# A change to a kernel

A Trainium2 kernel in raw Bass. Each change is traced through the code before it is run; then its result is given, and at the end why.

## The inputs

The reference program's inputs, by name, type and shape:

~~~text
x: float32 [100000, 16]
src: int32 [50000]
dst: int32 [50000]
edge_attr_2: float32 [50000, 2]
edge_attr_8: float32 [50000, 8]
edge_weight: float32 [50000]
node_vec1: float32 [100000, 1]
L0_gnn_weight: float32 [16]
L0_gnn_self_loop_weight: float32 []
L1_gnn_weight: float32 [4, 4, 16, 16]
L2_gnn_ln_g_n: float32 [16]
L2_gnn_ln_b_n: float32 [16]
L2_gnn_We_n: float32 [8, 128]
L2_gnn_be_n: float32 [128]
L2_gnn_Wr_n: float32 [16, 8]
L2_gnn_b_n: float32 [8]
L2_gnn_ln_g_r: float32 [16]
L2_gnn_ln_b_r: float32 [16]
L2_gnn_We_r: float32 [8, 128]
L2_gnn_be_r: float32 [128]
L2_gnn_Wr_r: float32 [16, 8]
L2_gnn_b_r: float32 [8]
L3_gnn_W_msg_tp: float32 [16, 8, 16]
L3_gnn_W_msg_lin: float32 [16, 16]
L3_gnn_W_upd_tp: float32 [16, 16, 16]
L3_gnn_W_upd_lin: float32 [16, 16]
~~~

## The kernel

This version passes the check below. Parts that the changes do not touch are left out, as marked.

~~~python
import concourse.bass as bass
from concourse import mybir
from contextlib import ExitStack
P = 128
N, E, D = 100000, 50000, 16
COLS = 784
NPAD = P * COLS
BC = 16
NB = COLS // BC
BW = BC * D
ROWS = 3
JB = 17
NBS = ROWS * JB
JW = JB * 28
CH = 112
NCH = COLS // CH
CW = CH * D
PER = CH // BC
FULL = N // COLS
LAST = N - FULL * COLS
WIDE = FULL // 16 * 16
ET = E // P
REST = E - ET * P
EC = 392
VS, GS = 14, 28
NAT = ET + 1
T = 440
G = 8
GROUPS = T // G
RING = 4
FD, FS = 21, 13
D_EW, D_SRC, D_LO, D_HI, D_REV, D_FWD = 0, 1, 2, 3, 4, 12
S_FWD, S_UV, S_DST, S_LO, S_HI = 0, 8, 10, 11, 12
T2 = 8
A9 = T2 + 1
HALF = 8
ZW = T
BLANKS = 20
EPS = 1e-5
class Steps:
    def __init__(self, eng, sem):
        self.eng, self.sem, self.k = eng, sem, 0
    def did(self, instruction):
        self.k += 1
        instruction.then_inc(self.sem, 1)
    def settle(self):
        self.eng.wait_ge(self.sem, self.k)
def build_gnn(nc, x_in, src_in, dst_in, attr2_in, attr8_in, attr8_rev_in, ew_in, w0_in, slw_in, w1_in,
# ... lines 49 to 52 left out
    ALU, ACT, AX = mybir.AluOpType, mybir.ActivationFunctionType, mybir.AxisListType
    NORM_MSG = float((D * T2) ** -0.5)
    NORM_UPD = float((D * D) ** -0.5)
    NORM_LIN = float(D ** -0.5)
    ctx = ExitStack()
    with ctx:
        def sb(name, shape, dt=f32):
            return ctx.enter_context(nc.sbuf_tensor(name, shape, dt))
        def sem(name):
            return ctx.enter_context(nc.semaphore(name))
        table = nc.dram_tensor("table", (NPAD, D), f32)
        rec_by = [nc.dram_tensor("edges_by_dst", (P * T, FD), f32),
                  nc.dram_tensor("edges_by_src", (P * T, FS), f32)]
        scan = [nc.dram_tensor(f"scan{s}", (P, T * BW), f32) for s in range(2)]
        scan_by_column = nc.dram_tensor("scan_by_column", (P, T * BW), f32)
# ... lines 68 to 70 left out
        natS = sb("natS", [P, NAT * FS])
        work = sb("work", [P, 9216])
        ident = sb("ident", [P, P])
# ... lines 74 to 83 left out
        small = sb("small", [P, 5 * CH])
        at_hi = [sb(f"at_hi{p}", [P, G * BC]) for p in range(2)]
        hats = [sb(f"hats{p}", [P, G * 8]) for p in range(2)]
        rowmask = sb("rowmask", [P, 8])
        eps = sb("eps", [P, 1])
# ... lines 89 to 102 left out
        def stage(words, dt=f32):
            nonlocal at
            at += words
            ap = x[:, at - words:at]
            return ap.bitcast(dt) if dt != f32 else ap
# ... lines 108 to 111 left out
        OH = h[:, 0:NBS * EC // 2].bitcast(bf16).rearrange("p (j u) -> p j u", j=NBS)
        JG = NBS * GS
# ... lines 114 to 130 left out
        sq = [work[:, (1 + i) * CW:(2 + i) * CW] for i in range(2)]
        nat_at = 0
        def late(words):
            nonlocal nat_at
            nat_at += words
            return natD[:, nat_at - words:nat_at]
# ... lines 137 to 143 left out
        basis = late(G * D)
        prod = late(2048)
        rootT = late(4 * P)
        rootH = late(2 * P)
        W4 = W1
        uA = prod[:, 0:CW]
        assert nat_at <= NAT * FD, nat_at
        sq2 = work[:, 3 * CW:4 * CW]
        small2 = natS[:, 4096:4096 + 4 * CH]
        outer, outerT = prod[:, 1024:1536], prod[:, 1536:2048]
        wide = [natS[:, i * 1024:(i + 1) * 1024] for i in range(4)]
        def sums_at(c, j):
            if c % 2:
                return work[:, 2048 + j * BW:2048 + (j + 1) * BW]
            o = 2048 + j * BW if j < 4 else nat_at - (PER - j) * BW
            return natD[:, o:o + BW]
        siluT, tC = work[:, 4096:4096 + CW], work[:, 4096 + CW:4096 + 2 * CW]
        tD = work[:, 0:CW]
        halves = [prod[:, i * 512:(i + 1) * 512] for i in range(4)]
        in_natS = [natS[:, i * 2048:(i + 1) * 2048] for i in range(2)]
        accs = [[prod, work[:, 6144:8192]], in_natS, in_natS, [work[:, 7168:9216], in_natS[1]]]
        psK = ctx.enter_context(nc.psum_tensor("psK", [P, 2048], f32))
        psX = ctx.enter_context(nc.psum_tensor("psX", [P, 2048], f32))
        psT = psX[:, 0:512]
        psP = [psX[:, 512:1024], psX[:, 1024:1536]]
        psR = psX[:, 1536:2048]
        product_at = psP + [psK[:, 0:512], psK[:, 512:1024]]
        raw = [psR[:, 256 + i * P:256 + (i + 1) * P] for i in range(2)]
        psQ = [psX[:, 0:1024], psX[:, 1024:2048]]
        pre = [ps[:, :].rearrange("p (b c) -> p b c", c=512)[:, 0:ROWS, 0:JW] for ps in (psX, psK)]
        mixb = psK[:, 0:CW]
        means = [psX[:, i * CH:(i + 1) * CH] for i in range(2)]
        sdevs = [psX[:, 512 + i * 512:512 + i * 512 + CH] for i in range(2)]
        masks = sem("masks")
        blanks = sem("blanks")
        cleared = sem("cleared")
        ids_in = sem("ids_in")
        attrs_in = sem("attrs_in")
        small_in = sem("small_in")
        weights = sem("weights")
        x_in_sem = sem("x_in")
        unstaged = sem("unstaged")
# ... lines 186 to 199 left out
        dve_step = sem("dve_step")
        names = ("taken", "outer", "bandT", "bandS", "prod", "used", "preact", "silu", "hats", "hatsraw",
                 "abs", "lo", "spread", "summed", "run")
        lacks = [("outer", "bandT", "bandS", "prod", "used", "preact", "silu", "hats", "hatsraw"),
                 ("taken", "preact", "silu"),
                 ("taken", "outer", "preact", "silu", "hats", "hatsraw"),
                 ("taken", "outer", "hats", "hatsraw")]
        ed = [{n: sem(f"e{l}_{n}") for n in names if n not in lacks[l]} for l in range(4)]
        gath = [sem(f"gath{k}") for k in range(RING)]
        rec_in = [sem(f"rec{k}") for k in range(RING)]
        run_out = [sem(f"out{p}") for p in range(2)]
        nnames = ("load0", "load1", "scaled", "mixed", "relu", "took", "center", "square", "varsum", "sdev", "norm",
                  "floor", "center2", "square2", "varsum2", "store")
        lacks = [("load0", "load1", "scaled", "mixed", "relu", "took", "floor", "center2", "square2", "varsum2"),
                 ("floor", "center2", "square2", "varsum2"), ("scaled", "mixed", "varsum"),
                 ("scaled", "mixed", "relu", "floor", "center2", "square2", "varsum2")]
        nd = [{n: sem(f"n{l}_{n}") for n in nnames if n not in lacks[l]} for l in range(4)]
        unames = ("load0", "load1", "filled", "emptied", "prod", "used", "half", "preact", "silu", "resid", "done")
        up = {n: sem(f"u_{n}") for n in unames}
        root_s = {n: sem(f"r_{n}") for n in ("rows", "rowsS", "sums", "added")}
        def v3(ap, f=D):
            return ap.rearrange("p (u f) -> p u f", f=f)
        def node_rows(t):
            return t.ap().rearrange("(p c) f -> p (c f)", p=P)
        def slots(s):
            return rec_by[s].ap().rearrange("(p t) f -> p (t f)", p=P)
        def at_chunk(t, c):
            return t[:, c * CW:(c + 1) * CW]
        FIELDS = [FD, FS]
        ORDER = [0, 1, 0, 1]
        LO, HI, ROW = [D_LO, S_LO], [D_HI, S_HI], [D_SRC, S_DST]
        def field(l, k, f, n=1):
            F = FIELDS[ORDER[l]]
            return v3(rec[k][:, 0:G * F], F)[:, :, f:f + n]
        def turns(g, n):
            return g // n + 1
        def past(l, k, n):
            return l * ((GROUPS - k + n - 1) // n)
        def fetched(l, g):
            return 16 * (past(l, g % RING, RING) + turns(g, RING))
        def gathered(l, g):
            return 16 * G * (past(l, g % RING, RING) + turns(g, RING))
        def kept_runs(l, g):
            return 16 * (past(l, g % 2, 2) + turns(g, 2))
        MASKS = 12
        CLEARED = 12
        IDS = 16 * 4
        ATTRS = 16 * 8
        SMALL = 16 * 2
        WEIGHTS = 16 * (2 + 8 * 13)
        LATE = 16 * 9
        NATIVE = 16 * NAT
        def last_run(c):
            return max(GROUPS - 2, (T - 1 - (NB - PER * (c + 1))) // G)
        def landed_run(c):
            return (T - 1 - (NB - PER * (c + 1))) // G
        TWOS = COLS // 8 - GROUPS
        def root_block(g):
            return (2 * g, 2) if g < TWOS else (g + TWOS, 1)
        QUADS = CH // 4
        DEEP = 4
        LAG = DEEP - 1
        PARTS = [(0, 4), (4, 3), (7, 4), (11, 3)]
        def bank_S(c, j):
            return 8 * c + j
        def bank_U(c, j):
            return 8 * c + 4 + j
        def products(q):
            return (wide[q % DEEP].rearrange("p (u k i) -> p u k i", k=D, i=D),
                    halves[q % DEEP].rearrange("p (u k i) -> p u k i", k=D, i=D // 2))
        block = ctx.enter_context(nc.Block())
        @block.sync
        def _(sp):
            def load(o, i, signal):
                sp.dma_start(o, i).then_inc(signal, 16)
            sp.wait_ge(cleared, CLEARED)
            with nc.allow_non_contiguous_dma(reason="the last column of edges and small weights"):
# ... lines 277 to 284 left out
                def empty(s):
                    w = BLANKS * FIELDS[s]
                    sp.dma_start(slots(s).rearrange("p (k w) -> p k w", w=w),
                                 blank[s][:, None, :].to_broadcast([P, T // BLANKS, w]))\
                        .then_inc(zeroed[s], 16)
# ... lines 290 to 316 left out
                for l in range(4):
                    s, e = ORDER[l], ed[l]
                    F = FIELDS[s]
                    def fetch(g):
                        sp.dma_start(rec[g % RING][:, 0:G * F], slots(s)[:, g * (G * F):(g + 1) * (G * F)])\
                            .then_inc(rec_in[g % RING], 16)
                    def keep_run(g):
                        sp.wait_ge(e["run"], G * g + G)
                        to = scan_by_column if l == 3 else scan[l % 2]
                        sp.dma_start(to.ap()[:, g * (G * BW):(g + 1) * (G * BW)], accs[l][g % 2])\
                            .then_inc(run_out[g % 2], 16)
# ... lines 328 to 341 left out
                    def runs_out(g):
                        for q in (g - 1, g):
                            sp.wait_ge(run_out[q % 2], kept_runs(l, q))
                    def last_tiles(c):
                        return [sp.value_load(last[s][0:1, bass.ds(j + c * PER, 1)], min_val=0, max_val=T - 1)
                                for j in range(PER)]
# ... lines 348 to 382 left out
        def _(pool):
            pool.memset(ident[:, :], 0.0).then_inc(masks, 1)
            pool.memset(lower[:, :], 1.0).then_inc(masks, 1)
            pool.memset(rowmask[:, :], 1.0).then_inc(masks, 1)
            pool.memset(padmask[:, :], 1.0).then_inc(masks, 1)
            pool.memset(allones[:, :], 1.0).then_inc(masks, 1)
            pool.iota(iota1[:, :], pattern=[[1, P]], base=1, channel_multiplier=0,
                      allow_small_or_imprecise_dtypes=True).then_inc(masks, 1)
            pool.iota(iotaT, pattern=[[1, T]], base=0, channel_multiplier=0,
                      allow_small_or_imprecise_dtypes=True).then_inc(masks, 1)
            for s in range(2):
                pool.memset(blank[s], 0.0).then_inc(blanks, 1)
# ... lines 395 to 410 left out
            def place(s):
                F, nat = FIELDS[s], (natD, natS)[s]
                pool.wait_ge(zeroed[s], 16)
                pool.wait_ge(copied, 6)
                for v in range(VS):
                    pool.wait_ge(places[s], v + 1)
                    for u in range(v * GS, min(v * GS + GS, NAT)):
                        n = REST if u == ET else P
                        pool.indirect_dma_start(
                            out=rec_by[s].ap(), out_offset=bass.IndirectOffsetOnAxis(ap=pos[s][0:n, u:u + 1], axis=0),
                            in_=nat[0:n, u * F:(u + 1) * F], in_offset=None).then_inc(placed[s], 16)
            place(0)
            for l in range(4):
                e = ed[l]
                used = e[("taken", "outer", "bandT", "bandT")[l]]
                F, f = FIELDS[ORDER[l]], ROW[ORDER[l]]
                pool.wait_ge(nd[l]["store"], 16 * NCH)
                for g in range(GROUPS):
                    k = g % RING
# ... lines 430 to 440 left out
            def finish(c):
                xs = x[:, bass.ds(c * CW, CW)]
                pool.wait_ge(up["emptied"], bank_U(c, 3) + 1)
                if c == 0:
                    pool.wait_ge(up["resid"], 1)
                nc.gpsimd.tensor_tensor(xs, xs, tC, ALU.add).then_inc(up["done"], 1)
            def update(c, first):
                for q in range(QUADS):
                    if q == 17 and not first:
                        finish(c - 1)
                    w, hf = products(q)
                    pool.wait_ge(up["used"], c * QUADS + (q + 1))
                    nc.gpsimd.tensor_tensor(hf, w[:, :, :, 0:8], w[:, :, :, 8:16], ALU.add).then_inc(up["half"], 1)
# ... lines 454 to 457 left out
        def _(pe):
            pe.wait_ge(masks, MASKS)
            def count(s):
                if s:
                    pe.wait_ge(kept, 1)
                for w, ps in ((allones, psX), (lower, psK)):
                    for b in range(ROWS):
                        if w is allones:
                            pe.wait_ge(in_block, ROWS * s + (b + 1))
                        for v in range(VS):
                            k = nc.tensor.matmul(v3(ps[:, b * 512:b * 512 + JW], GS), w[:, :],
                                                 OH[:, b * JB:(b + 1) * JB, v * GS:(v + 1) * GS],
                                                 start=v == 0, stop=v == VS - 1)
                    k.then_inc(counted, 1)
                pe.wait_ge(places[s], VS)
                nc.tensor.transpose(psK[:, 0:P], first128, ident[:, :]).then_inc(firstT, 1)
                pe.wait_ge(hits, s + 1)
                nc.tensor.matmul(psK[:, 512:512 + T], onesf, hitT, start=True, stop=True).then_inc(firstT, 1)
            count(0)
            count(1)
            pe.wait_ge(kept, 2)
            for l in range(4):
                e = ed[l]
                if l == 1:
                    pe.wait_ge(expanded, 1)
                if l == 2:
                    parts = [(s, 64 * q, 64, W2[s][:, q * 288:(q + 1) * 288]) for s in range(2) for q in range(2)]
                elif l == 3:
                    parts = [(0, 64 * m, 64, W3[:, m * 512:(m + 1) * 512]) for m in range(2)]
                else:
                    parts = []
# ... lines 489 to 503 left out
                def sums(q, half):
                    if half == 0:
                        pe.wait_ge(e["spread"], q + 1)
                        pe.wait_ge(e["lo"], q + 1)
                    if q:
                        pe.wait_ge(e["run"], q * G + (4 * half + 4 - G))
                    sums_of(q, range(4 * half, 4 * half + 4))
                def late_product(g, m):
                    s, row, high, w = parts[m]
                    if g == 1:
                        pe.wait_ge(e["used"], m + 1)
                    elif g > 1:
                        pe.wait_ge(e["run"], (g - 2) * G + 2 * (m - 1))
                    nc.tensor.matmul(psK[:, (m - 2) * 512:(m - 2) * 512 + w.shape[1]],
                                     featT[row:row + high, s * P:(s + 1) * P], w[row:row + high, :],
                                     start=True, stop=True).then_inc(e["prod"], 1)
                def upper_sums(g):
                    pe.wait_ge(e["spread"], g)
                    pe.wait_ge(e["lo"], g)
                    if g > 1:
                        pe.wait_ge(e["run"], (g - 1) * G)
                    sums_of(g - 1, range(4, 8))
                def lower_sums(g):
                    for b in range(2):
                        pe.wait_ge(e["used"], g * n + 3 + b)
                        sums_of(g - 1, (2 * b, 2 * b + 1))
                def product(g, m):
                    s, row, high, w = parts[m]
                    if g:
                        pe.wait_ge(e["used"], (g - 1) * n + (m + 1))
                    nc.tensor.matmul(psP[m % 2][:, 0:w.shape[1]], featT[row:row + high, s * P:(s + 1) * P],
                                     w[row:row + high, :],
                                     start=True, stop=True).then_inc(e["prod"], 1)
                def root_rows(g):
                    pe.wait_ge(root_s["rows"], g + 1)
                    for b in range(root_block(g)[1]):
                        nc.tensor.transpose(psT[:, 256 + b * P:256 + (b + 1) * P], rootH[:, b * P:(b + 1) * P],
                                            ident[:, :])
                def root_products(g):
                    pe.wait_ge(root_s["rowsS"], g + 1)
                    if g:
                        pe.wait_ge(root_s["added"], g)
                    for b in range(root_block(g)[1]):
                        for s in range(2):
                            kk = nc.tensor.matmul(psR[:, b * P:(b + 1) * P],
                                                  rootT[:, (2 * s + b) * P:(2 * s + b + 1) * P],
                                                  Wroot[s], start=s == 0, stop=s == 1)
                    kk.then_inc(root_s["sums"], 1)
                def outer_products(g):
                    pe.wait_ge(e["outer"], g + 1)
                    for m in range(4):
                        a = nc.tensor.transpose(psT[:, m * P:(m + 1) * P], outer[:, m * P:(m + 1) * P], ident[:, :])
                    a.then_inc(e["bandT"], 1)
                    pe.wait_ge(e["bandS"], g + 1)
                    if g:
                        pe.wait_ge(e["used"], g)
                    for m in range(4):
                        a = nc.tensor.matmul(psP[0][:, m * P:(m + 1) * P], outerT[:, m * P:(m + 1) * P], W1[:, 0:P],
                                             start=True, stop=True)
                    a.then_inc(e["prod"], 1)
# ... lines 564 to 579 left out
                        root_products(g)
                        if g:
                            upper_sums(g)
                            lower_sums(g)
                    elif g:
                        for half in range(2):
                            sums(g - 1, half)
                sums(GROUPS - 1, 0)
                sums(GROUPS - 1, 1)
                if l == 1:
                    pe.wait_ge(late_in, LATE)
                    nc.tensor.matmul(psR[:, 0:256], mlinT[0:D, :], upd[0:D, :], start=True, stop=True)\
                        .then_inc(w4_psum, 1)
                    pe.wait_ge(w4_ready, 1)
            def next_bank(n):
                if n >= 4:
                    pe.wait_ge(up["emptied"], n - 3)
                return (n % 4) * 512
            def silu_rows(c, j):
                pe.wait_ge(up["silu"], 2 * c + (1 + j // 2))
                o = next_bank(bank_S(c, j))
                b0, nb = PARTS[j]
                for b in range(nb):
                    k = nc.tensor.transpose(psK[:, o + b * P:o + (b + 1) * P], tC[:, (b0 + b) * P:(b0 + b + 1) * P],
                                            ident[:, :])
                k.then_inc(up["filled"], 1)
            def step_update(c, j):
                o = next_bank(bank_U(c, j))
                b0, nb = PARTS[j]
                for b in range(nb):
                    k = nc.tensor.matmul(psK[:, o + b * P:o + (b + 1) * P],
                                         siluT[:, (b0 + b) * P:(b0 + b + 1) * P], Wfin, start=True, stop=True)
                k.then_inc(up["filled"], 1)
# ... lines 613 to 637 left out
        def _(act):
            S = nc.scalar
            act.wait_ge(attrs_in, ATTRS)
            nd_, ns_ = v3(natD[:, :], FD), v3(natS[:, :], FS)
            S.activation(nd_[:, :, D_REV:D_REV + T2], v3(r8_s, T2)[:, 0:NAT, :], ACT.Copy).then_inc(copied, 1)
            S.activation(nd_[:, :, D_FWD + 1:D_FWD + A9], v3(a8_s, T2)[:, 0:NAT, :], ACT.Copy).then_inc(copied, 1)
            S.activation(nd_[:, :, D_EW], ew_s[:, 0:NAT], ACT.Copy).then_inc(copied, 1)
            S.activation(ns_[:, :, S_FWD:S_FWD + T2], v3(a8_s, T2)[:, 0:NAT, :], ACT.Copy).then_inc(copied, 1)
            S.activation(ns_[:, :, S_UV:S_UV + 2], v3(a2_s, 2)[:, 0:NAT, :], ACT.Copy).then_inc(copied, 1)
            var = small[:, CH:2 * CH]
            total2, sdev2 = small2[:, 2 * CH:3 * CH], small2[:, 3 * CH:4 * CH]
            def square(n, c, which=""):
                act.wait_ge(n["center" + which], c + 1)
                S.activation(sq2 if which else sq[c % 2], at_chunk(h, c), ACT.Square).then_inc(n["square" + which], 1)
            def root(n, c):
                act.wait_ge(n["varsum"], c + 1)
                S.activation(sdevs[c % 2], var, ACT.Sqrt, bias=eps[:, :], scale=1.0 / D).then_inc(n["sdev"], 1)
            def store(n, c):
                act.wait_ge(n["norm"], c + 1)
                act.dma_start(at_chunk(node_rows(table), c), at_chunk(h, c)).then_inc(n["store"], 16)
            def nodes(l):
                n = nd[l]
                def scaled(c):
                    if c:
                        act.wait_ge(n["took"], c)
                    S.activation(mixb, at_chunk(h, c), ACT.Copy, scale=slw1[:, :]).then_inc(n["scaled"], 1)
                def relu(c):
                    act.wait_ge(n["mixed"], c + 1)
                    S.activation(mixb, mixb, ACT.Relu).then_inc(n["relu"], 1)
                def odd_sums(c):
                    for q in (last_run(c) - 1, last_run(c)):
                        act.wait_ge(run_out[q % 2], kept_runs(0, q))
                    if c >= 2:
                        act.wait_ge(n["mixed"], c - 1)
                    for j in range(0, PER):
                        t = act.value_load(last[0][0:1, bass.ds(j + c * PER, 1)], min_val=0, max_val=T - 1)
                        act.dma_start(tin[1][:, bass.ds(j * BW, BW)], scan[0].ap()[:, bass.ds(t * BW, BW)])\
                            .then_inc(n["load1"], 16)
                if l == 2:
                    def root2(c):
                        act.wait_ge(n["varsum2"], c + 1)
                        S.activation(sdev2, total2, ACT.Sqrt).then_inc(n["sdev"], 1)
                    for c in range(NCH + 2):
                        if c >= 2:
                            root2(c - 2)
                        if c < NCH:
                            square(n, c)
                            if c:
                                act.wait_ge(n["center2"], c)
                            S.activation(uA, at_chunk(h, c), ACT.Relu).then_inc(n["relu"], 1)
                        if 1 <= c <= NCH:
                            square(n, c - 1, "2")
                        if c >= 2:
                            store(n, c - 2)
                    return
                if l == 1:
                    act.wait_ge(ed[0]["run"], GROUPS * G)
                    scaled(0)
                    act.wait_ge(ed[0]["summed"], GROUPS * 2)
                    odd_sums(1)
                for c in range(NCH + 1):
                    if l == 1 and c < NCH:
                        relu(c)
                        if c % 2 and c + 2 < NCH:
# ... lines 702 to 710 left out
            def edges(l):
                e = ed[l]
                def hat_factors(g):
                    k = g % RING
                    act.wait_ge(rec_in[k], fetched(l, g))
                    hv = hats[g % 2][:, :].rearrange("p (u c n) -> p u c n", c=2, n=4)
                    for m in range(4):
                        a = S.activation(hv[:, :, :, m], field(l, k, S_UV, 2), ACT.Abs, scale=1.5,
                                         bias=hatb[:, m:m + 1])
                    a.then_inc(e["hatsraw"], 1)
                    act.wait_ge(e["hatsraw"], g + 1)
                    S.activation(hats[g % 2][:, :], hats[g % 2][:, :], ACT.Relu, scale=-1.0, bias=one[:, :])\
                        .then_inc(e["hats"], 1)
                def partition_of(g):
                    to = at_lo[g % 2]
                    act.wait_ge(rec_in[g % RING], fetched(l, g))
                    if g >= 2:
                        act.wait_ge(e["summed"], (g - 1) * 2)
                    for t in range(G):
                        a = S.activation(to[:, t * P:(t + 1) * P], iota1[:, :], ACT.Abs,
                                         bias=field(l, g % RING, LO[ORDER[l]])[:, t, :])
                    a.then_inc(e["abs"], 1)
                    act.wait_ge(e["abs"], g + 1)
                    S.activation(to, to, ACT.Relu, scale=-1.0, bias=one[:, :]).then_inc(e["lo"], 1)
                def root_rows(g):
                    o, nb = root_block(g)
                    S.activation(rootH[:, 0:nb * P], h[:, o * P:(o + nb) * P], ACT.Copy).then_inc(root_s["rows"], 1)
                def features(g):
                    act.wait_ge(e["bandT"], g + 1)
                    if l == 1:
                        S.activation(outerT, psT, ACT.Copy).then_inc(e["bandS"], 1)
                        return
                    ps = psT[:, (g % 2) * P:(g % 2 + 1) * P]
# ... lines 744 to 762 left out
                for g in range(GROUPS):
# ... lines 764 to 768 left out
                    if l == 3:
                        act.wait_ge(e["preact"], g + 1)
                        S.activation(raw[g % 2], basis, ACT.Silu, scale=NORM_MSG).then_inc(e["silu"], 1)
            def expand():
                act.wait_ge(weights, WEIGHTS)
# ... lines 774 to 796 left out
            HW = CW // 2
            def emptied(n, out, j, scale=1.0):
                act.wait_ge(up["filled"], n + 1)
                b0, nb = PARTS[j]
                o = (n % 4) * 512
                return S.activation(out[:, b0 * P:(b0 + nb) * P], psK[:, o:o + nb * P], ACT.Copy, scale=scale)\
                    .then_inc(up["emptied"], 1)
            def silu(c, half):
                act.wait_ge(up["preact"], 2 * c + (half + 1))
                S.activation(tC[:, half * HW:(half + 1) * HW], tD[:, half * HW:(half + 1) * HW], ACT.Silu,
                             scale=NORM_UPD).then_inc(up["silu"], 1)
            def move(c, j):
                emptied(bank_S(c, j), siluT, j)
            def take_update(c, j):
                emptied(bank_U(c, j), tC, j, NORM_LIN)
            def store_out(c):
                for a, b in ((0, WIDE), (WIDE, FULL)):
                    act.dma_start(out[a * COLS:b * COLS, :].rearrange("(p c) f -> p (c f)", c=COLS)
                                  [:, bass.ds(c * CW, CW)], x[a:b, bass.ds(c * CW, CW)]).then_inc(stored, 16)
# ... lines 816 to 845 left out
        def _(dve):
            V = nc.vector
            own = Steps(dve, dve_step)
            def clear(t, value=0.0):
                V.memset(t, value).then_inc(cleared, 1)
# ... lines 851 to 866 left out
            def bc(ap, f=D):
                return ap[:, :, None].to_broadcast([P, ap.shape[1], f])
# ... lines 869 to 888 left out
            def sort(s):
# ... lines 890 to 900 left out
                A, B, C, I = tiny
# ... lines 902 to 904 left out
                def b4(t):
                    return t.rearrange("p (b j) -> p b j", b=ROWS)
# ... lines 907 to 934 left out
                for v in range(VS):
# ... lines 936 to 945 left out
                    V.scalar_tensor_tensor(pos[s][:, v * GS:(v + 1) * GS], posi[1], float(T), posi[2],
                                           ALU.mult, ALU.add).then_inc(places[s], 1)
                    if v < VS - 1:
                        own.did(V.tensor_tensor(nxt, hit, now, ALU.add))
# ... lines 950 to 955 left out
                dve.wait_ge(firstT, 2 * s + 2)
                V.tensor_scalar(keep[s][:, :], psK[:, 512:512 + T], -1.0, 1.0, ALU.mult, ALU.add).then_inc(kept, 1)
            var = small[:, CH:2 * CH]
            mean2, floor2, total2, sdev2 = [small2[:, i * CH:(i + 1) * CH] for i in range(4)]
            def load_wait(n, c):
                dve.wait_ge(n[f"load{c % 2}"], 16 * PER * (c // 2 + 1))
            def mean_of(t, m):
                own.did(V.tensor_reduce(m, v3(t), AX.X, ALU.add))
            def center(t, m, c, done):
                V.scalar_tensor_tensor(v3(at_chunk(h, c)), bc(m), -1.0 / D, v3(t), ALU.mult, ALU.add).then_inc(done, 1)
            def nodes(l):
                n = nd[l]
                if l == 2:
                    return nodes_twice(n)
                def mix(c):
                    load_wait(n, c)
                    dve.wait_ge(n["scaled"], c + 1)
                    V.tensor_tensor(mixb, mixb, tin[c % 2], ALU.add).then_inc(n["mixed"], 1)
                if l == 0:
                    dve.wait_ge(x_in_sem, 16 * 4)
                for c in range(NCH + 1):
                    if c < NCH:
                        xs = at_chunk(x, c)
                        if l == 1:
                            mix(c)
                            dve.wait_ge(n["relu"], c + 1)
                            V.scalar_tensor_tensor(xs, mixb, 1.0, xs, ALU.min, ALU.add)\
                                .then_inc(n["took"], 1)
                            dve.wait_ge(n["took"], c + 1)
                        if l == 3:
                            load_wait(n, c)
                            V.tensor_tensor(xs, xs, tin[c % 2], ALU.add).then_inc(n["took"], 1)
                            dve.wait_ge(n["took"], c + 1)
                        mean_of(xs, means[c % 2])
                    if c:
                        dve.wait_ge(n["square"], c)
                        V.tensor_reduce(var, v3(sq[(c - 1) % 2]), AX.X, ALU.add).then_inc(n["varsum"], 1)
                    if c < NCH:
                        own.settle()
                        center(xs, means[c % 2], c, n["center"])
                    if c:
                        sdev, hs = sdevs[(c - 1) % 2], at_chunk(h, c - 1)
                        dve.wait_ge(n["sdev"], c)
                        own.did(V.reciprocal(sdev, sdev))
                        own.settle()
                        V.scalar_tensor_tensor(v3(hs), v3(hs), 0.0, bc(sdev), ALU.max, ALU.mult).then_inc(n["norm"], 1)
            def nodes_twice(n):
                for c in range(NCH + 2):
                    if c < NCH:
                        xs = at_chunk(x, c)
                        load_wait(n, c)
                        V.tensor_tensor(xs, xs, tin[c % 2], ALU.add).then_inc(n["took"], 1)
                        dve.wait_ge(n["took"], c + 1)
                        mean_of(xs, means[c % 2])
                    if c >= 2:
                        dve.wait_ge(n["square2"], c - 1)
                        own.did(V.tensor_reduce(var, v3(sq2), AX.X, ALU.add))
                    if c < NCH or c >= 2:
                        own.settle()
                    if c >= 2:
                        V.scalar_tensor_tensor(total2, var, 1.0 / D, floor2, ALU.mult, ALU.add)\
                            .then_inc(n["varsum2"], 1)
                    if c < NCH:
                        center(xs, means[c % 2], c, n["center"])
                    if 1 <= c <= NCH:
                        dve.wait_ge(n["square"], c)
                        if c >= 2:
                            dve.wait_ge(n["varsum2"], c - 1)
                        own.did(V.tensor_reduce(var, v3(sq[(c - 1) % 2]), AX.X, ALU.add))
                        dve.wait_ge(n["relu"], c)
                        own.did(V.tensor_reduce(mean2, v3(uA), AX.X, ALU.add))
                        own.settle()
                        V.tensor_scalar(floor2, var, EPS / D, EPS * EPS, ALU.mult, ALU.add).then_inc(n["floor"], 1)
                        dve.wait_ge(n["floor"], c)
                        center(uA, mean2, c - 1, n["center2"])
                    if c >= 2:
                        hs = at_chunk(h, c - 2)
                        dve.wait_ge(n["sdev"], c - 1)
                        own.did(V.reciprocal(sdev2, sdev2))
                        own.settle()
                        V.tensor_tensor(v3(hs), v3(hs), bc(sdev2), ALU.mult).then_inc(n["norm"], 1)
            def edges(l):
                s, e = ORDER[l], ed[l]
                acc = accs[l]
                def columns(g):
                    dve.wait_ge(rec_in[g % RING], fetched(l, g))
                    own.did(V.tensor_tensor(v3(at_hi[g % 2][:, :], BC), iota16[:, None, :].to_broadcast([P, G, BC]),
                                            field(l, g % RING, HI[s]).to_broadcast([P, G, BC]), ALU.is_equal))
                def spread_out(g):
                    par = g % 2
                    V.tensor_tensor(spread[par].rearrange("p (u c f) -> p u c f", c=BC, f=D),
                                    v3(at_hi[par][:, :], BC)[:, :, :, None].to_broadcast([P, G, BC, D]),
                                    v3(raw[par])[:, :, None, :].to_broadcast([P, G, BC, D]), ALU.mult)\
                        .then_inc(e["spread"], 1)
                def run(q):
                    par = q % 2
                    for t in range(G):
# ... lines 1053 to 1062 left out
                        V.scalar_tensor_tensor(acc[par][:, t * BW:(t + 1) * BW], was,
                                               keep[s][:, q * G + t:q * G + t + 1], psK[:, t * BW:(t + 1) * BW],
                                               ALU.mult, ALU.add).then_inc(e["run"], 1)
                def hat_of(k, coordinate):
                    return hats[k % 2][:, :].rearrange("p (u c n) -> p u c n", c=2, n=4)[:, :, coordinate, :]
                def outer_rows(g):
                    k = g % RING
                    dve.wait_ge(e["hats"], g + 1)
                    dve.wait_ge(gath[k], gathered(l, g))
                    V.tensor_tensor(outer.rearrange("p (u b i) -> p u b i", b=4, i=D),
                                    v3(rows[k][:, :])[:, :, None, :].to_broadcast([P, G, 4, D]),
                                    hat_of(k, 1)[:, :, :, None].to_broadcast([P, G, 4, D]), ALU.mult)\
                        .then_inc(e["outer"], 1)
                def messages(g):
                    k, par = g % RING, g % 2
                    if l == 0:
                        dve.wait_ge(gath[k], gathered(l, g))
                        V.tensor_tensor(v3(raw[par]), v3(rows[k][:, :]),
                                        field(l, k, D_EW).to_broadcast([P, G, D]), ALU.mult).then_inc(e["taken"], 1)
                        columns(g)
                        dve.wait_ge(e["taken"], g + 1)
# ... lines 1084 to 1097 left out
                    elif l == 2:
                        columns(g)
                        for m in range(4):
# ... lines 1101 to 1103 left out
                            V.tensor_tensor(prod[:, m * 288:(m + 1) * 288]
                                            .rearrange("p (u o t) -> p u o t", o=HALF, t=A9),
                                            product_at[m][:, 0:288].rearrange("p (u o t) -> p u o t", o=HALF, t=A9),
                                            at.to_broadcast([P, 4, HALF, A9]), ALU.mult).then_inc(e["used"], 1)
                        dve.wait_ge(e["used"], g * 4 + 4)
                        dve.wait_ge(root_s["sums"], g + 1)
# ... lines 1110 to 1113 left out
                    else:
                        columns(g)
                        for m in range(2):
                            dve.wait_ge(e["prod"], g * 2 + (m + 1))
                            V.tensor_tensor(prod[:, m * 512:(m + 1) * 512].rearrange("p (u h j) -> p u h j", h=D, j=T2),
                                            psP[m % 2].rearrange("p (u h j) -> p u h j", h=D, j=T2),
                                            field(l, k, S_FWD, T2)[:, 4 * m:4 * m + 4, None, :]
                                            .to_broadcast([P, 4, D, T2]), ALU.mult).then_inc(e["used"], 1)
                        dve.wait_ge(e["used"], g * 2 + 2)
                        V.tensor_reduce(v3(basis), prod[:, 0:1024].rearrange("p (u h j) -> p u h j", h=D, j=T2),
                                        AX.X, ALU.add).then_inc(e["preact"], 1)
                def root(g):
                    o, nb = root_block(g)
                    xs = x[:, o * P:(o + nb) * P]
                    dve.wait_ge(root_s["sums"], g + 1)
                    V.tensor_tensor(xs, xs, psR[:, 0:nb * P], ALU.add).then_inc(root_s["added"], 1)
                    dve.wait_ge(root_s["added"], g + 1)
                    V.tensor_tensor(v3(xs), v3(xs), bias16[:, None, :].to_broadcast([P, nb * 8, D]), ALU.add)
# ... lines 1132 to 1137 left out
                def residual(g):
                    o, nb = root_block(g)
                    xs, hs = [t[:, o * P:(o + nb) * P] for t in (x, h)]
                    k = V.tensor_tensor(xs, xs, hs, ALU.add)
                    if g == GROUPS - 1:
                        k.then_inc(up["resid"], 1)
# ... lines 1144 to 1179 left out
            def halved(c, q):
                dve.wait_ge(up["half"], c * QUADS + (q + 1))
                k = V.tensor_reduce(v3(tD[:, 64 * q:64 * q + 64]), products(q)[1], AX.X, ALU.add)
                if (q + 1) % (QUADS // 2) == 0:
                    k.then_inc(up["preact"], 1)
# ... lines 1185 to 1212 left out
_INS = ["x", "src", "dst", "edge_attr_2", "edge_attr_8", "edge_attr_8_reversed", "edge_weight", "L0_gnn_weight",
# ... lines 1214 to 1217 left out
def kernel(**inputs):
# ... lines 1219 to 1225 left out
    for name in _INS:
# ... lines 1227 to 1229 left out
        args.append(nc.dram_tensor(f"in_{name}_dram", a.shape, _mybir.dt.from_np(a.dtype), kind="ExternalInput").ap())
    out = nc.dram_tensor("out_0_dram", (N, D), _mybir.dt.float32, kind="ExternalOutput").ap()
# ... lines 1232 to 1235 left out
~~~

## The check

Each version is built for the chip and then run in the instruction-level simulator with its race detector on. The run must end, and the outputs must be finite and agree with the reference within bounds. A version can fail by a data race, a semaphore race, a deadlock, NaN or inf, wrong values, a read of memory that it has not written, or a refusal by the build. The simulator fills memory that was never written with NaN and refuses most reads of bytes that still belong to an earlier tile. The race detector takes semaphore waits and drains, with what follows from them, as order. Queue order serves between TensorE's matmuls and transposes, except in the row-tile case below; on another engine it does not order a compute instruction's write after an earlier compute instruction's read, whatever the distance. It also counts as data races, when nothing orders them, two engines on one PSUM bank and 32-partition quadrant, reads included; two matmuls from different row tiles of one tiling mode into one bank and quadrant; and two Pool instructions in which different Q7 cores both read or both write the same 16 partitions, the cores being counted from each operand's start partition. A wait on an engine's compute instruction covers its earlier compute instructions. Most reads of SBUF or PSUM bytes last written under another tensor's name are refused, padding included.

## Change 1, to the kernel above

~~~diff
--- before.py
+++ after.py
@@ -150,6 +150,8 @@
         assert nat_at <= NAT * FD, nat_at
         sq2 = work[:, 3 * CW:4 * CW]
         small2 = natS[:, 4096:4096 + 4 * CH]
+        centering = natS[:, 4096 + 4 * CH:4096 + 4 * CH + P]
+        eps2 = natS[:, 4096 + 4 * CH + P:4096 + 4 * CH + P + 1]
         outer, outerT = prod[:, 1024:1536], prod[:, 1536:2048]
         wide = [natS[:, i * 1024:(i + 1) * 1024] for i in range(4)]
         def sums_at(c, j):
@@ -173,6 +175,8 @@
         pre = [ps[:, :].rearrange("p (b c) -> p b c", c=512)[:, 0:ROWS, 0:JW] for ps in (psX, psK)]
         mixb = psK[:, 0:CW]
         means = [psX[:, i * CH:(i + 1) * CH] for i in range(2)]
+        mean_2 = psX[:, CW:CW + CH]
+        psV = [psX[:, CW + CH:CW + 2 * CH], psK[:, CW:CW + CH]]
         sdevs = [psX[:, 512 + i * 512:512 + i * 512 + CH] for i in range(2)]
         masks = sem("masks")
         blanks = sem("blanks")
@@ -209,10 +213,10 @@
         rec_in = [sem(f"rec{k}") for k in range(RING)]
         run_out = [sem(f"out{p}") for p in range(2)]
         nnames = ("load0", "load1", "scaled", "mixed", "relu", "took", "center", "square", "varsum", "sdev", "norm",
-                  "floor", "center2", "square2", "varsum2", "store")
-        lacks = [("load0", "load1", "scaled", "mixed", "relu", "took", "floor", "center2", "square2", "varsum2"),
-                 ("floor", "center2", "square2", "varsum2"), ("scaled", "mixed", "varsum"),
-                 ("scaled", "mixed", "relu", "floor", "center2", "square2", "varsum2")]
+                  "turned", "center2", "square2", "moved", "varsum2", "store")
+        lacks = [("load0", "load1", "scaled", "mixed", "relu", "took", "turned", "center2", "square2", "moved", "varsum2"),
+                 ("turned", "center2", "square2", "moved", "varsum2"), ("scaled", "mixed"),
+                 ("scaled", "mixed", "relu", "center2", "square2", "moved", "varsum2")]
         nd = [{n: sem(f"n{l}_{n}") for n in nnames if n not in lacks[l]} for l in range(4)]
         unames = ("load0", "load1", "filled", "emptied", "prod", "used", "half", "preact", "silu", "resid", "done")
         up = {n: sem(f"u_{n}") for n in unames}
@@ -476,6 +480,32 @@
             count(0)
             count(1)
             pe.wait_ge(kept, 2)
+            def node_sums(l):
+                n = nd[l]
+                for c in range(NCH):
+                    pe.wait_ge(n["center"], c + 1)
+                    if c:
+                        pe.wait_ge(n["square"], c)
+                    for b in range(CW // P):
+                        k = nc.tensor.transpose(psK[:, b * P:(b + 1) * P],
+                                                h[:, c * CW + b * P:c * CW + (b + 1) * P], ident[:, :])
+                    k.then_inc(n["turned"], 1)
+                    if l == 2:
+                        pe.wait_ge(n["relu"], c + 1)
+                        if c:
+                            pe.wait_ge(n["square2"], c)
+                            pe.wait_ge(n["moved"], c)
+                        for b in range(CW // P):
+                            k = nc.tensor.matmul(psX[:, b * P:(b + 1) * P], uA[:, b * P:(b + 1) * P], centering,
+                                                 start=True, stop=True)
+                        k.then_inc(n["center2"], 1)
+                    pe.wait_ge(n["square"], c + 1)
+                    if c:
+                        pe.wait_ge(n["varsum2"] if l == 2 else n["sdev"], c)
+                    for b in range(CW // P):
+                        k = nc.tensor.matmul(psV[l - 2][:, b * 8:(b + 1) * 8], sq[0][:, b * P:(b + 1) * P],
+                                             rowmask[:, :], start=True, stop=True)
+                    k.then_inc(n["varsum"], 1)
             for l in range(4):
                 e = ed[l]
                 if l == 1:
@@ -586,7 +616,10 @@
                             sums(g - 1, half)
                 sums(GROUPS - 1, 0)
                 sums(GROUPS - 1, 1)
+                if l == 1 or l == 2:
+                    node_sums(l + 1)
                 if l == 1:
+                    pe.wait_ge(nd[2]["moved"], NCH)
                     pe.wait_ge(late_in, LATE)
                     nc.tensor.matmul(psR[:, 0:256], mlinT[0:D, :], upd[0:D, :], start=True, stop=True)\
                         .then_inc(w4_psum, 1)
@@ -673,22 +706,44 @@
                         t = act.value_load(last[0][0:1, bass.ds(j + c * PER, 1)], min_val=0, max_val=T - 1)
                         act.dma_start(tin[1][:, bass.ds(j * BW, BW)], scan[0].ap()[:, bass.ds(t * BW, BW)])\
                             .then_inc(n["load1"], 16)
+                def square_turned(c):
+                    if c:
+                        act.wait_ge(n["varsum"], c)
+                    S.activation(sq[0], psK[:, 0:CW], ACT.Square).then_inc(n["square"], 1)
                 if l == 2:
                     def root2(c):
                         act.wait_ge(n["varsum2"], c + 1)
-                        S.activation(sdev2, total2, ACT.Sqrt).then_inc(n["sdev"], 1)
+                        S.activation(sdev2, total2, ACT.Sqrt, bias=eps2, scale=1.0 / D).then_inc(n["sdev"], 1)
                     for c in range(NCH + 2):
-                        if c >= 2:
-                            root2(c - 2)
                         if c < NCH:
-                            square(n, c)
+                            act.wait_ge(n["turned"], c + 1)
                             if c:
                                 act.wait_ge(n["center2"], c)
-                            S.activation(uA, at_chunk(h, c), ACT.Relu).then_inc(n["relu"], 1)
-                        if 1 <= c <= NCH:
-                            square(n, c - 1, "2")
+                            S.activation(uA, psK[:, 0:CW], ACT.Relu).then_inc(n["relu"], 1)
                         if c >= 2:
                             store(n, c - 2)
+                        if c < NCH:
+                            square_turned(c)
+                        if 1 <= c <= NCH:
+                            root2(c - 1)
+                        if c < NCH:
+                            act.wait_ge(n["center2"], c + 1)
+                            if c:
+                                act.wait_ge(n["varsum2"], c)
+                            S.activation(sq2, psX[:, 0:CW], ACT.Square).then_inc(n["square2"], 1)
+                            S.activation(at_chunk(h, c), psX[:, 0:CW], ACT.Copy).then_inc(n["moved"], 1)
+                    return
+                if l == 3:
+                    for c in range(NCH + 1):
+                        if c < NCH:
+                            act.wait_ge(n["turned"], c + 1)
+                            square_turned(c)
+                        if c:
+                            store(n, c - 1)
+                        if c < NCH:
+                            act.wait_ge(n["varsum"], c + 1)
+                            S.activation(sdevs[c % 2], psV[1], ACT.Sqrt, bias=eps[:, :], scale=1.0 / D)\
+                                .then_inc(n["sdev"], 1)
                     return
                 if l == 1:
                     act.wait_ge(ed[0]["run"], GROUPS * G)
@@ -987,53 +1042,49 @@
                             V.tensor_tensor(xs, xs, tin[c % 2], ALU.add).then_inc(n["took"], 1)
                             dve.wait_ge(n["took"], c + 1)
                         mean_of(xs, means[c % 2])
-                    if c:
+                    if c and l != 3:
                         dve.wait_ge(n["square"], c)
                         V.tensor_reduce(var, v3(sq[(c - 1) % 2]), AX.X, ALU.add).then_inc(n["varsum"], 1)
                     if c < NCH:
                         own.settle()
                         center(xs, means[c % 2], c, n["center"])
                     if c:
+                        if l == 3:
+                            dve.wait_ge(n["turned"], c)
                         sdev, hs = sdevs[(c - 1) % 2], at_chunk(h, c - 1)
                         dve.wait_ge(n["sdev"], c)
                         own.did(V.reciprocal(sdev, sdev))
                         own.settle()
                         V.scalar_tensor_tensor(v3(hs), v3(hs), 0.0, bc(sdev), ALU.max, ALU.mult).then_inc(n["norm"], 1)
             def nodes_twice(n):
+                own.did(V.memset(eps2, EPS * EPS))
+                own.did(V.scalar_tensor_tensor(v3(centering), rowmask[:, :, None].to_broadcast([P, 8, D]), -1.0 / D,
+                                               v3(ident[:, :]), ALU.mult, ALU.add))
                 for c in range(NCH + 2):
                     if c < NCH:
                         xs = at_chunk(x, c)
                         load_wait(n, c)
                         V.tensor_tensor(xs, xs, tin[c % 2], ALU.add).then_inc(n["took"], 1)
                         dve.wait_ge(n["took"], c + 1)
-                        mean_of(xs, means[c % 2])
-                    if c >= 2:
-                        dve.wait_ge(n["square2"], c - 1)
-                        own.did(V.tensor_reduce(var, v3(sq2), AX.X, ALU.add))
-                    if c < NCH or c >= 2:
+                        mean_of(xs, mean_2)
                         own.settle()
-                    if c >= 2:
-                        V.scalar_tensor_tensor(total2, var, 1.0 / D, floor2, ALU.mult, ALU.add)\
-                            .then_inc(n["varsum2"], 1)
-                    if c < NCH:
-                        center(xs, means[c % 2], c, n["center"])
-                    if 1 <= c <= NCH:
-                        dve.wait_ge(n["square"], c)
-                        if c >= 2:
-                            dve.wait_ge(n["varsum2"], c - 1)
-                        own.did(V.tensor_reduce(var, v3(sq[(c - 1) % 2]), AX.X, ALU.add))
-                        dve.wait_ge(n["relu"], c)
-                        own.did(V.tensor_reduce(mean2, v3(uA), AX.X, ALU.add))
-                        own.settle()
-                        V.tensor_scalar(floor2, var, EPS / D, EPS * EPS, ALU.mult, ALU.add).then_inc(n["floor"], 1)
-                        dve.wait_ge(n["floor"], c)
-                        center(uA, mean2, c - 1, n["center2"])
+                        center(xs, mean_2, c, n["center"])
                     if c >= 2:
                         hs = at_chunk(h, c - 2)
                         dve.wait_ge(n["sdev"], c - 1)
                         own.did(V.reciprocal(sdev2, sdev2))
                         own.settle()
                         V.tensor_tensor(v3(hs), v3(hs), bc(sdev2), ALU.mult).then_inc(n["norm"], 1)
+                    if 1 <= c <= NCH:
+                        dve.wait_ge(n["square2"], c)
+                        own.did(V.tensor_reduce(var, v3(sq2), AX.X, ALU.add))
+                        dve.wait_ge(n["varsum"], c)
+                        dve.wait_ge(n["moved"], c)
+                        if c >= 2:
+                            dve.wait_ge(n["norm"], c - 1)
+                        own.settle()
+                        V.scalar_tensor_tensor(total2, psV[0], EPS, var, ALU.mult, ALU.add)\
+                            .then_inc(n["varsum2"], 1)
             def edges(l):
                 s, e = ORDER[l], ed[l]
                 acc = accs[l]
~~~

### Trace

1. The hunks, in order.
 - Buffers: `centering` is natS words 4544:4672 and `eps2` is word 4672.
 - PSUM: CW = 112*16 = 1792, so `mean_2` is psX[1792:1904], `psV[0]` is psX[1904:2016] and `psV[1]` is psK[1792:1904].
 - Semaphores: `turned` and `moved` are added, `floor` is dropped, and layer 2 gains `varsum`.
 - PE: new `node_sums(l)`, called after the edges of layers 1 and 2. There is also a wait on `nd[2]["moved"]` before the w4 matmul.
 - ACT: `square_turned`, a rewritten layer 2 loop and a new layer 3 loop.
 - DVE: layer 3 no longer reduces the variance, and `nodes_twice` is rewritten.

2. Bounds and first writers. natS holds NAT*FS = 391*13 = 5083 words, so word 4672 fits, and `small2` ends at 4544. `in_natS` ends at 4096. `centering` and `eps2` are written by DVE at the head of `nodes_twice`. `own.settle()` comes before the first `center`, whose increment PE waits on before it reads `centering`. ACT reaches `eps2` only after `varsum2`. Both names have a writer before a reader.

3. PSUM banks. A bank is 512 fp32 words, and psX and psK are four banks each.
 - `psX[:, 0:CW]` spans words 0:1792: banks 0, 1, 2 and half of bank 3 (1536:1792).
 - `mean_2` and `psV[0]` also lie in bank 3 of psX.
 - `psK[:, 0:CW]` and `psV[1]` likewise share bank 3 of psK.
 - All of these accesses cover 128 partitions, so every quadrant is shared. The Trainium skill's PSUM page states that two engines on one bank and quadrant collide, reads included and at disjoint columns too.

4. Operand legality. `scalar_tensor_tensor(total2, psV[0], EPS, var, ...)` has one PSUM input. The new DVE and ACT PSUM operands are fp32. Each matmul output of 128 or 8 columns stays in one bank: block 11 ends at 1536, and block 12 starts there. The fp32 transposes go to psK against `ident`. `centering` is 128x128, and `rowmask` is 128x8. Nothing here is refused by a stated rule.

5. Could the new waits deadlock? Layer 2, c=0:
 - DVE centers chunk 0 (center=1), then in iteration 1 centers chunk 1 (center=2) with no wait on PE or ACT.
 - PE transposes (turned=1) and waits relu>=1.
 - ACT does relu(0), then `square_turned(0)`, and waits center2>=1.
 - PE runs the centering matmuls (center2=1), waits square>=1, and runs the sums (varsum=1).
 - ACT does square2 and moved. DVE takes square2>=1, varsum>=1 and moved>=1, then varsum2=1.

 Middle trip c=3: PE needs center>=4, square>=3, relu>=4, square2>=3, moved>=3, square>=4 and varsum2>=3. ACT at c=3 needs turned>=4, center2>=3, norm>=2, varsum>=3, varsum2>=3 and then center2>=4. DVE gives varsum2=3 at the end of its iteration 3, after center=4, and its wait sdev>=2 was met in ACT's c=2. Last: ACT at c=7 does root2(6) and at c=8 store(6) on norm>=7, which DVE gives at c=8 after sdev>=7. Moved reaches 7 for the w4 wait. No cycle appears in the printed lines.

6. Is PE's variance matmul ordered against ACT's reads of psX bank 3? Take c=0. After center2=1 PE waits only `pe.wait_ge(n["square"], c + 1)`, since the varsum2 wait is under `if c`. It then writes psX[1904:2016], bank 3. ACT, after issuing `square_turned(0)`, waits `n["center2"] >= 1` and reads `psX[:, 0:CW]` twice, for `square2` and `moved`. Those reads take in words 1536:1792, bank 3.
 - square=1 precedes both sides, and so does center2=1. Neither side waits on the other.
 - ACT's next wait on `varsum` is in `square_turned(1)`, after both reads. PE's next waits on `square2` and `moved` are at c=1, after the write.
 - At c=1 ACT's read waits varsum2>=1 and center2>=2, while PE's write waits square>=2 and varsum2>=1. They are again unordered.

 The two accesses are concurrent in every trip. This is a bank conflict between PE writing and ACT reading, independent of the left-out lines.

7. Is DVE's use of `mean_2` ordered with PE's centering matmul? In DVE iteration 1, after `load_wait(n, 1)` and `took`, `mean_of(xs, mean_2)` writes bank 3 and `center` reads it. PE may then be writing blocks 12 and 13 of chunk 0, having waited center>=1 and relu>=1. DVE waits on neither `center2` nor `moved` before mean_of(1); its first waits on `square2`, `varsum` and `moved` come later in that iteration. Nor does PE's c=0 write wait center>=2. The loads by sync are partly left out, but the printed waits give no order. The old means sat in bank 0 of psX with no PE or ACT traffic there in layer 2's node phase, so the conflict is new. By iteration 2, mean_of(2) follows moved>=1 from iteration 1, yet center2(1) by PE waits only relu>=2, square2>=1 and moved>=1, so it conflicts again.

8. Layer 3 on psK bank 3. ACT's Sqrt reads `psV[1]` after varsum>=c+1. PE's next transposes write blocks 12 and 13 of the same bank after center>=c+2 and square>=c+1. The wait on `sdev` comes only after those transposes. DVE gives center(1) before it waits sdev>=1. So transpose(1) and sqrt(0) are unordered: a third conflict of the same kind, met later.

9. Data overwrites elsewhere. `moved` writes h chunk c after center2>=c+1, which follows PE's transposes that read it. DVE's norm waits on sdev, which ACT issues behind the previous moved, and DVE has itself waited on moved>=c-1. In layer 3 the extra `turned` wait guards h before norm. uA is rewritten after center2>=c, which covers PE's earlier reads of it. sq[0] is rewritten after varsum>=c. These close.

10. Values. The centering matrix is ident minus rowmask/16, built on an identity with 8 blocks of 16, so it subtracts means block by block. total2/16 + EPS*EPS matches the old floor2 + var/D formula: (var2 + EPS*var)/D + EPS*EPS. No wrong value is visible.

11. Weighing. Legality, values and waiting cycles raise nothing. Three PSUM bank conflicts stand, first met in layer 2 at chunk 0: PE's `psV[0]` write against ACT's `psX[:, 0:CW]` reads, and PE's centering matmul against DVE's `mean_2`. The first rests only on printed lines and holds on every schedule, because no semaphore path joins the two accesses. The forecast is a data race by bank conflict.

Verdict before the run: it fails with a data race (chance of passing: 4 in 100).

### Result

The version failed with a data race.

~~~text
PsumBankConflict: PSUM bank conflict (core 0): PE WRITE(psX) and the earlier DVE READ(psX) both use PSUM bank 7, partitions 0-31, and nothing orders them: the earlier instruction is DVE instruction #1881 and engine PE is only synchronized with DVE instructions through #1878.
Prior Instruction I-27509 : DVE TensorScalarPtr wait:S[dve_step]>=616 out=[dt.float32@h_set+1792:[[12544, 128], [1, 1792]]] in=[dt.float32@psX_set+1792:[[2048, 128], [1, 112], [0, 16]], -0.0625, dt.float32@x_set+1792:[[12544, 128], [1, 1792]]] op0=AluOpType.mult reverse0=False op1=AluOpType.add reverse1=False apply_transpose=False is_tensor_scalar_addr=False is_scalar_tensor_tensor=True is_tensor_tensor_scan=False negate_second_output=False  update:S[n2_center]++1
Current Instruction I-14428 :  PE Matmult out=[dt.float32@psX_set+1536:[[2048, 128], [1, 128]]] in=[dt.float32@natS_set+4544:[[5083, 128], [1, 128]], dt.float32@natD_set+6912:[[8211, 128], [1, 128]]] start_tensor_calc=True stop_tensor_calc=True tile_size=(128, 128) tile_position=(0, 0) 
~~~

## Trying a fix

Step 7 found it: DVE #1881 is `center` reading `mean_2` at psX+1792, and the PE Matmult at psX+1536 is block 12 of the centering, both in bank 7. Repair: means in SBUF, where `small2` lost its mean; for steps 6 and 8, sums in psK, transposes waiting.

~~~diff
--- before.py
+++ after.py
@@ -176,6 +176,6 @@
         mixb = psK[:, 0:CW]
         means = [psX[:, i * CH:(i + 1) * CH] for i in range(2)]
-        mean_2 = psX[:, CW:CW + CH]
-        psV = [psX[:, CW + CH:CW + 2 * CH], psK[:, CW:CW + CH]]
+        mean_2 = small2[:, 0:CH]
+        psV = [psK[:, CW:CW + CH]] * 2
         sdevs = [psX[:, 512 + i * 512:512 + i * 512 + CH] for i in range(2)]
         masks = sem("masks")
@@ -487,4 +487,5 @@
                     if c:
                         pe.wait_ge(n["square"], c)
+                        pe.wait_ge(n["varsum2"] if l == 2 else n["sdev"], c)
                     for b in range(CW // P):
                         k = nc.tensor.transpose(psK[:, b * P:(b + 1) * P],
@@ -501,6 +502,4 @@
                         k.then_inc(n["center2"], 1)
                     pe.wait_ge(n["square"], c + 1)
-                    if c:
-                        pe.wait_ge(n["varsum2"] if l == 2 else n["sdev"], c)
                     for b in range(CW // P):
                         k = nc.tensor.matmul(psV[l - 2][:, b * 8:(b + 1) * 8], sq[0][:, b * P:(b + 1) * P],
~~~

In layer 2's node phase psX is left to PE and ACT, joined by `center2`, `square2` and `moved`. In psK the order is transposes, ACT reads up to `square`, sums, the reader, then the next transposes behind `varsum2` or `sdev`. The earlier wait could deadlock, but `varsum2` = c and `sdev` = c need only chunk c-1's transposes. Left-out users of natS or psK near the layer's ends remain the main risk. Chance of passing: 83 in 100.

The patched version passed the check.

The pass confirms that the conflicts of steps 6 to 8 are gone without a deadlock; neither `mean_2` in `small2` nor the moved wait was tested alone. The cure gives up some overlap: all 14 transposes of a chunk wait for the previous chunk's `varsum2` or `sdev`, although only blocks 12 and 13 share the bank of `psV`. The patched version was not run on a chip.

## Why change 1 failed

The rule is the Trainium skill's, on its PSUM page: a TensorE write and a VectorE read in one bank and quadrant collide even at disjoint columns, raising an error and mostly spoiling the read. Before the change PE's only printed work between the edges of layers 1 and 2 was the `w4_psum` matmul, into another bank: DVE made the sums by reduction, and in the node phase of layer 2 only it used the means' bank. A chip would be harmed whenever the two accesses overlap in time (not run).

The trace in hindsight. The forecast was right, and step 7 names the reported pair. Step 11 put the `psV[0]` conflict beside it as certain; that conflict follows from the printed code, but the message does not report it.

Step 7's "waits only relu>=2, square2>=1 and moved>=1" is false: trip 1 also waits center >= 2 and square >= 1. The conflict stands.

Step 11's "Three PSUM bank conflicts" undercounts. DVE's `mean_2` for chunk 1 is also unordered with PE's `psV[0]` write and ACT's `psX[:, 0:CW]` reads for chunk 0, and DVE's `total2` read of `psV[0]` for chunk 0 with PE's centering of chunk 1, which does not wait for `varsum2`.

Step 7's load order and step 10's contents of `rowmask` and `ident` rest on left-out lines; the message settles only the former.

The patched version closes these too: in layer 2's node phase DVE no longer touches `psX`, and PE's transposes wait for the reader of `psV`.

To carry over. When two engines use one PSUM bank in the same 32-partition quadrant, as when small statistics are packed into the unused tail beside a matmul output, check that waits order every pair of their accesses, within a trip and across trips, even where the columns are disjoint.
